# A change to a kernel

A Trainium2 kernel in raw Bass. Each change is traced through the code before it is run; then its result is given, and at the end why.

## The inputs

From the reference program:

~~~python
kernel_name = 'mk_vit_tower_cls_d1_tok_img768_r4_33856c'
~~~

The reference program's inputs, by name, type and shape:

~~~text
x: float32 [64, 224, 224, 3]
cls_tok: float32 [1, 1, 192]
L0_tok_W: float32 [3840, 192]
L0_tok_b: float32 [192]
L0_attn_ww1: float32 [2304, 192]
L0_attn_ww2: float32 [192, 768]
L0_attn_bb2: float32 [192]
L0_attn_sx1: float32 []
L0_attn_zx1: float32 []
L0_attn_sw1: float32 []
L0_attn_zw1: float32 []
L0_attn_sq: float32 []
L0_attn_zq: float32 []
L0_attn_sk: float32 []
L0_attn_zk: float32 []
L0_attn_sa: float32 []
L0_attn_za: float32 []
L0_attn_sv: float32 []
L0_attn_zv: float32 []
L0_attn_sx2: float32 []
L0_attn_zx2: float32 []
L0_attn_sw2: float32 []
L0_attn_zw2: float32 []
L0_ffn_w_in: float32 [1024, 192]
L0_ffn_g_in: float32 [192]
L0_ffn_w_out: float32 [192, 512]
L0_ffn_g_out: float32 [512]
~~~

## The kernel

This version passes the check below. Parts that the changes do not touch are left out, as marked.

~~~python
import concourse.bass as bass
from concourse import mybir
from contextlib import ExitStack
def vit_tower_kernel(nc, xt, w_tok, tok_b, cls_tok, w1t, w2t, bb2, quant, w_in_t, g_in, w_out_t, g_out,
                     h_res, x_int, z_row, out):
    fp32, bf16, i16, i32 = mybir.dt.float32, mybir.dt.bfloat16, mybir.dt.int16, mybir.dt.int32
    ALU = mybir.AluOpType
    ACT = mybir.ActivationFunctionType
    AX = mybir.AxisListType
    B, N, D = out.shape
    HEADS, DH = 12, 64
    INNER = HEADS * DH
# ... lines 13 to 18 left out
    HID = g_out.shape[0]
    PACK = 6
    LN_EPS, RMS_EPS, Q_EPS = 1e-5, 1e-6, 1e-5
    SX1, ZX1, SW1, ZW1, SQ, ZQ, SK, ZK, SA, ZA, SV, ZV, SX2, ZX2, SW2, ZW2 = range(16)
    ctx = ExitStack()
    with ctx:
        def sb(name, shape, dt):
            return ctx.enter_context(nc.sbuf_tensor(name, shape, dt))
        def sem(name):
            return ctx.enter_context(nc.semaphore(name))
        def wait(eng, s, value):
            if isinstance(value, int) and value <= 0:
                return
            eng.wait_ge(s, value)
        def wait_apart(eng, s, value):
            wait(eng, s, value)
            if not isinstance(value, int):
                eng.sem_inc(s_apart[eng.engine], 1)
        psum = ctx.enter_context(nc.psum_tensor("psum", [128, 8, 512], fp32))
        ident = sb("ident", [128, 128], bf16)
        ones = sb("ones", [128, 128], fp32)
        neg_half = sb("neg_half", [128, PACK], fp32)
# ... lines 41 to 52 left out
        goutb = sb("goutb", [128, HID], fp32)
        clsb = sb("clsb", [128, D], fp32)
        NR, NF, ND = KC * 5 * D, 4 * KC * D, 4 * D
        NX, NH = PACK * KC * 128, 2 * PACK * D
# ... lines 57 to 60 left out
        big = sb("big", [128, o_st + 3 * INNER], fp32)
# ... lines 62 to 65 left out
        hb, hp = [big[:, o_h + k * NH:o_h + (k + 1) * NH].rearrange("p (a b c) -> p a b c", a=2, b=PACK)
# ... lines 67 to 73 left out
        xb = big[:, o_xb:o_st].bitcast(bf16).rearrange("p (a b c) -> p a b c", a=2, b=PACK)
# ... lines 75 to 81 left out
        wdeq = sb("wdeq", [128, 2], fp32)
# ... lines 83 to 89 left out
        HN, NZ = HEADS * N, 224
        ex = big[:, 0:6 * HN].rearrange("p (i t h n) -> p i t h n", i=3, t=2, h=HEADS)
        zb = big[:, 6 * HN:8 * HN].rearrange("p (i h n) -> p i h n", i=2, h=HEADS)
        o_pt, n_pt = 8 * HN, 2 * HEADS * (N + 1)
# ... lines 94 to 124 left out
        s_xb = sem("x_quantised")
        s_hp = sem("h_plus_bias_ready")
        s_h1 = [sem(f"h_stored_{p}") for p in range(2)]
        s_x1 = [sem(f"x_stored_{p}") for p in range(2)]
# ... lines 129 to 137 left out
        s_pad = sem("softmax_sum_padded")
# ... lines 139 to 142 left out
        s_zrow = sem("softmax_inverse_stored")
        s_pi = sem("probs_int16_ready")
        s_pb = sem("probs_quantised")
        s_ob = sem("heads_quantised")
# ... lines 147 to 153 stand in the diff
        s_sq0 = sem("ffn_first_square")
        s_wq = sem("weights_quantised")
        s_wdeq4 = sem("weight_scales_laid_out")
        s_wsc = sem("ternary_scale_step")
        s_t3o = [sem(f"ffn_stored_{p}") for p in range(2)]
        block = ctx.enter_context(nc.Block())
        INSIDE, TOP, BOTTOM, LEFT, RIGHT = 4, 1, 7, 3, 5
        CORNERS = [(0, 2), (6, 8)]
        SEQ = [("inside", 0, k) for k in range(6)] + [("edge", 0, k) for k in range(2)] + [("corner", 0, 0)] \
# ... lines 163 to 171 stand in the diff
        def slots_in(i):
            return 3 if i == CORNER else PACK
        def emb_at(i, s):
# ... lines 175 to 179 left out
        def stores_at(i):
            return 16 * sum(5 if k == CORNER else PACK for k in range(i % 2, i + 1, 2))
        def bank_of_tile(i, s):
            return s if i < JOIN else (PACK * (i - JOIN) + s + 3) % 5
        def bank_read_at(i, s):
            if i < JOIN:
                k = i - 1 if i - 1 != CORNER or s < 2 else i - 2
                return h_at(k, s) if k >= 0 else 0
            n = PACK * (i - JOIN) + s
            return h_at(JOIN - 1, (n + 3) % 5) if n < 5 else h_at(JOIN + (n - 5) // PACK, (n - 5) % PACK)
        MIXED = (1, 4)
        def weight_of(cls, chunk):
# ... lines 192 to 195 left out
            if col == 2 and chunk in MIXED:
                return wmix[:, MIXED.index(chunk), by_row, :]
# ... lines 198 to 233 left out
        def exists(b, d):
            return 0 <= b + d < B
# ... lines 236 to 248 left out
        NT = B * N // 128
        RT = B * N - NT * 128
        NPAIR = NT // 2 + 1
        LAGS = 7
        UNROLL = 4
        h_att = h_res.rearrange("b n d -> (b n) d")
        x_rows = x_int[0:B * N, :].rearrange("(b n) d -> b n d", b=B)
        out = out.rearrange("b n d -> (b n) d")
        tin = sb("tin", [128, 2, 2, D], fp32)
        tres = sb("tres", [128, 2, 2, D], fp32)
        st3 = sb("st3", [128, 2, 2, 6], fp32)
        mv3 = sb("mv3", [128, 2, 2, 2], fp32)
        zc = sb("zc", [128, 2, 2, D], fp32)
        zi3 = sb("zi3", [128, 2, 2, D], i16)
# ... lines 263 to 270 stand in the diff
        pt = sb("pt", [128, 2, 8, 2, 2], fp32)
        wdeq4 = sb("wdeq4", [128, 2, 2], fp32)
        ft = sb("ft", [128, 4, 2, 2], fp32)
        MS, RMS, MAX, T_, A127, INV, S_ = range(7)
        def val(which, par, k, rows, n=None):
            return pt[0:rows, (par, 1 - par)[which], k, which, 0:n]
        def pair_of(t):
            def pair(lag):
                if not isinstance(t, int):
                    return 128, 2
                return (128, 2) if 0 <= t - lag < NPAIR - 1 else (RT, 1) if t - lag == NPAIR - 1 else None
            return pair
        def over_pairs(eng, step):
# ... lines 284 to 286 left out
            whole = (NPAIR - 1 - first) // UNROLL * UNROLL
# ... lines 288 to 290 left out
            for t in range(first + whole, NPAIR + LAGS):
                step(t, t % 2, t % 4)
        def pair_rows(dram, j, rows, n):
            return dram[bass.ds(j * 256, rows * n), :].rearrange("(a p) d -> p a d", p=rows)
        def loads_of(j, par):
            return 16 * ((j - par) // 2 + 1) if isinstance(j, int) else 8 * (j - par) + 16
        EARLY = 4
        def images(image_step, first, last):
            for b in range(first, last + 1):
                image_step(b, b % 2, b % 3)
# ... lines 301 to 303 left out
        def wait_added(eng, t):
            last = (256 * (t + 1) - 1) // N if t < 8 else B - 1
            for p in range(2):
                wait(eng, s_added[p], 32 * ((last - p) // 2 + 1))
# ... lines 308 to 316 left out
        def tile_rows(dram, i, s):
            kind, half, k = SEQ[i]
            far, g = divmod(s, 3)
            if kind == "inside":
                return dst_rows(dram, 2 * k + 1 + far, 1 + 4 * g, half, True)
            if k == 0:
                return dst_rows(dram, far * (GRID - 1), 1 + 4 * g, half, True)
            return dst_rows(dram, 1 + 4 * g, far * (GRID - 1), half, False)
        def corner_rows(dram):
            for c, (y, x) in enumerate([(0, 0), (0, GRID - 1), (GRID - 1, 0), (GRID - 1, GRID - 1)]):
                p0 = (c % 2) * B
                yield (p0, p0 + B, c // 2), dram[:, 1 + y * GRID + x, :]
            yield (0, B, 2), dram[:, 0, :]
        @block.sync
        def _(sp):
            for c in range(KC):
                sp.dma_start(wraw[:, c, :, :], w_tok[:, c, :, :]).then_inc(s_wraw[c], 16)
                sp.dma_start(xring[:, c, :], xt[c:c + 1, :, :].rearrange("a p n -> p (a n)")).then_inc(s_x[c], 16)
            sp.dma_start(sc[:, :], quant.partition_broadcast(128)).then_inc(s_quant, 16)
            for dst, src in ((tokb, tok_b), (bb2b, bb2), (ginb, g_in), (goutb, g_out)):
                sp.dma_start(dst[:, :], src.partition_broadcast(128)).then_inc(s_bias, 16)
            sp.dma_start(clsb[:, :], cls_tok.partition_broadcast(128)).then_inc(s_bias, 16)
            sp.wait_ge(s_stepp, 4)
            sp.dma_start(x_int[B * N:B * N + 16, :], vi[0:16, 0, 0, 0:XW].bitcast(bf16)).then_inc(s_xpad, 16)
            def load_pack(i):
                for s in range(tiles_in(i)):
                    k = i - 1 if s < tiles_in(i - 1) else i - 2
                    sp.wait_ge(s_emb, emb_at(k, s))
                    j = emb_at(i, s) - 1
                    sp.dma_start(xring[:, s, :], xt[j:j + 1, :, :].rearrange("a p n -> p (a n)")).then_inc(s_x[s], 16)
            def store_pack(i):
                sp.wait_ge(s_xb, i + 1)
                for s in range(PACK):
                    sp.dma_start(tile_rows(x_rows, i, s), xb[:, i % 2, s, :]).then_inc(s_x1[i % 2], 16)
                sp.wait_ge(s_hp, i + 1)
                for s in range(PACK):
                    sp.dma_start(tile_rows(h_res, i, s), hp[:, i % 2, s, :]).then_inc(s_h1[i % 2], 16)
            def load_xT(image):
# ... lines 355 to 394 stand in the diff
                        wait_added(sp, t + 1)
                    wait_apart(sp, s_t["zc"], t)
                    sp.dma_start(tin[0:r, oth, 0:n, :], pair_rows(h_att, t + 1, r, n)).then_inc(s_t3[oth], 16)
            images(image_step, 0, B + 4)
            wait_added(sp, 0)
            sp.dma_start(tin[:, 0, :, :], pair_rows(h_att, 0, 128, 2)).then_inc(s_t3[0], 16)
            pairs(pair_step, 0, EARLY - 1)
            over_pairs(sp, pair_step)
            for p in range(2):
# ... lines 404 to 409 stand in the diff
                par = i % 2
                if i == CORNER:
                    for rows, dst in corner_rows(x_rows):
                        act.dma_start(dst, xb[rows[0]:rows[1], par, rows[2], :]).then_inc(s_x1[par], 16)
                    for rows, dst in corner_rows(h_res):
# ... lines 415 to 422 stand in the diff
                act.dma_start(stage[0:w.shape[0], 0:w.shape[1]], w).then_inc(s_stage_in, 16)
# ... lines 424 to 432 stand in the diff
            def read_piece(b, par, n):
                kind, k, d = PIECES[n]
                if not exists(b, d):
# ... lines 436 to 439 left out
                if kind == "qk":
                    if k == 0:
                        wait(act, s_qkb, b + 2)
                    act.activation(qki[:, k, :, :], psum[:, bank, 0:2 * N]
# ... lines 444 to 446 left out
                elif kind == "v":
                    t, half = k // 2, k % 2
                    r, W = TOK[t][1], INNER // 2
                    if k == 0:
                        wait(act, s_vb, im - 1)
                    act.activation(vi[0:r, ip, t, half * W:(half + 1) * W], psum[0:r, bank, 0:W], ACT.Copy,
                                   scale=factor[F_V]).then_inc(evac[kind], 1)
                elif kind == "y":
                    if im > 1:
                        wait(act, s_added[ip], added(im, ip))
                    act.activation(att[:, ip, :, :], psum[:, bank, 0:2 * D].rearrange("p (t d) -> p t d", t=2),
                                   ACT.Copy, scale=factor[F_Y]).then_inc(evac[kind], 1)
                else:
                    if k == 0:
                        wait(act, s_ob, im - 1)
                    act.activation(oi[:, ip, 2 * k:2 * k + 2, :], psum[:, bank, 0:2 * N]
                                   .rearrange("p (c n) -> p c n", c=2), ACT.Copy,
                                   scale=factor[F_O]).then_inc(evac[kind], 1)
            act.wait_ge(s_step, CONST_STEPS)
# ... lines 466 to 469 left out
            def image_step(b, par, tri):
                n = 0
                for u in range(U1):
                    U = U1 * b + u
                    if exists(b, 0):
                        g, t, r = u // 2, u % 2, TOK[u % 2][1]
                        act.wait_ge(s_scores, U + 1)
                        wait(act, s_pi, 2 * b - 5 + t)
                        act.activation(ex[0:r, tri, t, 4 * g:4 * g + 4, :].rearrange("p (a h) n -> p a h n", a=2),
                                       psum[0:r, 2 * t:2 * t + 2, 0:2 * N]
                                       .rearrange("p a (h n) -> p a h n", h=2), ACT.Exp,
                                       scale=factor[F_EXP]).then_inc(s_exp, 1)
# ... lines 482 to 487 stand in the diff
                if at := pair(2):
                    r, n = at
                    act.wait_ge(s_t["xT_summed"], t - 1)
                    act.activation(zT3[:, par, 0:n, :, 0:r], psum[0:KH, 4, :].bitcast(i16)[:, 0:512]
                                   .rearrange("p (a c n) -> p a c n", a=2, c=2)[:, 0:n, :, 0:r], ACT.Copy)\
                       .then_inc(s_t["xT_read"], 1)
                if at := pair(5):
                    r, n = at
                    act.wait_ge(s_t["yT_summed"], t - 4)
                    act.activation(yT3[:, 0:n, :, 0:r], psum[:, 5, :].bitcast(i16)
                                   .rearrange("p (a c n) -> p a c n", a=2, c=4)[:, 0:n, :, 0:r], ACT.Copy)\
                       .then_inc(s_t["yT_read"], 1)
                if at := pair(3):
                    r, n = at
                    for a in range(n):
                        act.wait_ge(s_t["hid"], 2 * (t - 3) + a + 1)
                        act.wait_ge(s_t["dequant"], t - 2)
                        wait(act, s_t["y"], 2 * (t - 4) + a + 1)
                        act.activation(silu[0:r, a, :], psum[0:r, 2 * a + 1, :], ACT.Silu,
                                       scale=ft[0:r, (q + 2) % 4, 0, a:a + 1]).then_inc(s_t["silu"], 1)
                if at := pair(4):
                    r, n = at
                    act.wait_ge(s_t["factors"], t)
                    wait(act, s_t["yT_summed"], t - 5)
                    for a in range(n):
                        ins = act.activation(yi3[0:r, par, a, :], yg[0:r, par, a, :], ACT.Copy,
                                             scale=pt[0:r, oth, S_, 1, a:a + 1])
                    ins.then_inc(s_t["yi"], 1)
                if at := pair(1):
                    r, n = at
                    act.wait_ge(s_t["factors"], t)
                    wait(act, s_t["xT_summed"], t - 2)
                    for a in range(n):
                        ins = act.activation(zi3[0:r, oth, a, :], zc[0:r, oth, a, :], ACT.Copy,
                                             scale=pt[0:r, oth, S_, 0, a:a + 1])
                    ins.then_inc(s_t["xi"], 1)
                if at := pair(3):
                    r, n = at
# ... lines 526 to 532 stand in the diff
                        ins = act.activation(ysq[0:r, :], yy[0:r, a, :], ACT.Square,
                                             accum_out=pt[0:r, par, T_, 1, a:a + 1])
                        if a == 0:
                            ins.then_inc(s_sq0, 1)
                    if n == 1:
                        act.wait_ge(s_sq0, t - 2)
# ... lines 539 to 554 stand in the diff
            pairs(pair_step, 2, EARLY - 1)
            images(image_step, B + 4, B + 4)
            over_pairs(act, pair_step)
        @block.gpsimd
        def _(pool):
            nc.gpsimd.memset(ident[:, :], 0.0).then_inc(s_stepp, 1)
            nc.gpsimd.memset(ones[:, :], 1.0).then_inc(s_stepp, 1)
            nc.gpsimd.memset(neg_half[:, :], -0.5).then_inc(s_stepp, 1)
# ... lines 563 to 568 left out
            for count, (dst, one, two) in enumerate(folds()):
# ... lines 570 to 572 left out
                else:
                    nc.gpsimd.tensor_tensor(dst, one, two, ALU.add).then_inc(s_weffe, 1)
                pool.wait_ge(s_weffe, count + 1)
            pool.wait_ge(s_bias, 80)
            pool.wait_ge(s_step, CONST_STEPS)
            def pack_factors(i):
                par, k, s0, s1, r = i % 2, i, 0, slots_in(i), 128
                pool.wait_ge(s_mv, k + 1)
                nc.gpsimd.tensor_scalar(ve[0:r, s0:s1], mv[0:r, par, s0:s1, 1], LN_EPS, None, ALU.add)\
                    .then_inc(s_ve, 1)
                pool.wait_ge(s_ve, k + 1)
                nc.gpsimd.tensor_tensor(rstd[0:r, s0:s1], ve[0:r, s0:s1], neg_half[0:r, s0:s1], ALU.pow)\
                    .then_inc(s_rstd, 1)
                pool.wait_ge(s_rstd, k + 1)
                nc.gpsimd.tensor_scalar(rs[0:r, par, s0:s1], rstd[0:r, s0:s1], inv[0:r, SX1:SX1 + 1], None,
                                        ALU.mult).then_inc(s_rs, 1)
                if i > 1:
                    pool.wait_ge(s_h1[par], stores_at(i - 2))
                nc.gpsimd.tensor_tensor(hp[0:r, par, s0:s1, :], hb[0:r, par, s0:s1, :],
                                        bb2b[0:r, :].unsqueeze(1).to_broadcast([r, s1 - s0, D]), ALU.add)\
                    .then_inc(s_hp, 1)
            for i in range(LAST + 1):
                pack_factors(i)
            def image_step(b, par, tri):
                if b == 4:
                    for p in range(2):
                        pool.wait_ge(s_h1[p], stores_at(LAST - (LAST - p) % 2))
                if has_unit(b, -4 * U1):
                    wait_apart(pool, evac["y"], b - 3)
                    for t, (t0, r) in enumerate(TOK):
                        pool.dma_start(h_res[bass.ds(b - 4, 1), t0:t0 + r, :].rearrange("a n d -> (a n) d"),
                                       att[0:r, par, t, :], accum_op=ALU.add).then_inc(s_added[par], 16)
            def pair_step(t, par, q):
                pair, oth, g = pair_of(t), 1 - par, nc.gpsimd
                if at := pair(4):
# ... lines 608 to 617 stand in the diff
                    wait_apart(pool, s_t["mean_var"], t + 1)
                    wait_apart(pool, s_t["factors"], t - 1)
                    g.tensor_scalar(val(0, par, MS, r, n), mv3[0:r, par, 0:n, 1], 1.0 + RMS_EPS,
                                    LN_EPS * RMS_EPS, ALU.mult, ALU.add).then_inc(s_t["vareps"], 1)
                    pool.wait_ge(s_t["vareps"], t + 1)
                    g.tensor_tensor(val(0, par, RMS, r, n), val(0, par, MS, r, n), neg_half[0:r, 0:n], ALU.pow)\
                        .then_inc(s_t["x_rms"], 1)
                if at := pair(3):
                    r, n = at
                    for a in range(n):
# ... lines 628 to 634 stand in the diff
            images(image_step, B + 2, B + 2)
            pairs(pair_step, 2, EARLY - 1)
            images(image_step, B + 3, B + 3)
            over_pairs(pool, pair_step)
# ... lines 639 to 644 stand in the diff
                    .then_inc(s_weff0, 1)
            dve.wait_ge(s_quant, 16)
            n = [0]
            def const(ins):
                ins.then_inc(s_step, 1)
                n[0] += 1
                dve.wait_ge(s_step, n[0])
            const(v.reciprocal(inv[:, :], sc[:, :]))
            const(v.tensor_copy(zi[:, :], sc[:, :]))
            const(v.tensor_copy(zr[:, :], zi[:, :]))
            const(v.tensor_scalar(lo[:, :], zr[:, :], -1.0, None, ALU.mult))
            const(v.tensor_scalar(hi[:, :], zr[:, :], -1.0, 15.0, ALU.mult, ALU.add))
            def col(t, k):
                return t[:, k:k + 1]
            const(v.tensor_tensor(col(prod, 0), col(sc, SX1), col(sc, SW1), ALU.mult))
            const(v.tensor_tensor(col(fac, F_Q), col(prod, 0), col(inv, SQ), ALU.mult))
            const(v.tensor_tensor(col(fac, F_K), col(prod, 0), col(inv, SK), ALU.mult))
            const(v.tensor_tensor(col(fac, F_V), col(prod, 0), col(inv, SV), ALU.mult))
            const(v.tensor_tensor(col(prod, 1), col(sc, SQ), col(sc, SK), ALU.mult))
            const(v.tensor_scalar(col(fac, F_EXP), col(prod, 1), float(DH) ** -0.5, None, ALU.mult))
            const(v.tensor_tensor(col(prod, 2), col(sc, SA), col(sc, SV), ALU.mult))
            const(v.tensor_tensor(col(fac, F_O), col(prod, 2), col(inv, SX2), ALU.mult))
# ... lines 667 to 672 stand in the diff
            const(v.memset(ob[:, :, N:N + 1], 0.0))
            const(v.memset(pt[...], 0.0))
            const(v.memset(zti[:, :, :], 0.0))
            const(v.memset(sa_hot[:, :, :], 0.0))
            for g in range(3):
                const(v.tensor_copy(sa_hot[:, g, g:g + 1], col(sc, SA)))
# ... lines 679 to 681 left out
            def slot_stats(i, s):
                par, k = i % 2, h_at(i, s)
                if s < tiles_in(i):
                    dve.wait_ge(s_emb, emb_at(i, s))
                    v.tensor_tensor(hb[:, par, s, :], psum[:, bank_of_tile(i, s), 0:D], tokb[:, :], ALU.add)\
# ... lines 687 to 691 left out
            def quantise(i):
                par, n = i % 2, slots_in(i)
                dve.wait_ge(s_rs, i + 1)
                for s in range(n):
                    ins = v.tensor_scalar(xi[:, s, :], hb[:, par, s, :], mv[:, par, s, 0:1],
                                          rs[:, par, s:s + 1], ALU.subtract, ALU.mult)
                ins.then_inc(s_xi, 1)
                dve.wait_ge(s_xi, i + 1)
                if i > 1:
                    dve.wait_ge(s_x1[par], stores_at(i - 2))
                clip(xb[:, par, 0:n, 0:D], xi[:, 0:n, :], None, 128, ZX1)
                clip(xb[:, par, 0:n, D:XW], xi[:, 0:n, 128:D], None, 128, ZX1).then_inc(s_xb, 1)
            def pack_stats(i, s0, s1):
                if s0 == 0 and i > 1:
                    dve.wait_ge(s_hp, i - 1)
# ... lines 707 to 712 left out
                ins.then_inc(s_mv, 1)
                if i > 0:
                    quantise(i - 1)
# ... lines 716 to 722 stand in the diff
                    .then_inc(s_stage_free, 1)
                dve.wait_ge(s_stage_free, n + 1)
                v.tensor_scalar(dst, stage_i[0:rows, 0:cols], low, high, ALU.max, ALU.min).then_inc(s_wq, 1)
            def ternary_sum(k, rows, cols):
                v.tensor_reduce(wsum[0:rows, k:k + 1], stage[0:rows, 0:cols], AX.X, ALU.add,
                                apply_absolute_value=True).then_inc(s_wsum, 1)
            def ternary_scale(k, rows, cols):
                dve.wait_ge(s_wmean, k + 1)
                v.tensor_scalar(wdeq[:, k:k + 1], psum[:, 7, k:k + 1], 1.0 / (rows * cols), Q_EPS,
                                ALU.mult, ALU.max).then_inc(s_wsc, 1)
# ... lines 733 to 741 stand in the diff
                    quantise_weight(0, 128, 6 * INNER, w1b[:, :, :].rearrange("p c n -> p (c n)"),
                                    inv[:, SW1:SW1 + 1], lo[:, ZW1:ZW1 + 1], hi[:, ZW1:ZW1 + 1])
                elif n_w == 1:
                    quantise_weight(1, 128, KC * D, w2b[:, :, :].rearrange("p c n -> p (c n)"),
                                    inv[:, SW2:SW2 + 1], lo[:, ZW2:ZW2 + 1], hi[:, ZW2:ZW2 + 1])
                elif n_w == 2:
                    ternary_sum(0, KH, 4 * HID)
                elif n_w == 3:
                    ternary_scale(0, KH, 4 * HID)
                    quantise_weight(2, KH, 4 * HID, winb[:, :, :].rearrange("p c n -> p (c n)"),
                                    wsc[0:KH, 0:1], -1.0, 1.0)
                elif n_w == 4:
                    ternary_sum(1, 128, 4 * D)
# ... lines 755 to 765 stand in the diff
                step = s_t["step"]
                def factors(phase):
                    x, y = pair(1), pair(4)
                    if not x and not y:
                        return
                    if phase == 0:
# ... lines 772 to 774 left out
                        if y:
                            dve.wait_ge(s_t["y_rms"], t - 3)
                            dve.wait_ge(s_t["y_amax"], t - 3)
                        v.tensor_tensor(V(T_), V(RMS), V(MAX), ALU.mult).then_inc(step, 1)
                    elif phase == 1:
                        dve.wait_ge(step, 3 * t - 2)
                        v.tensor_scalar(V(A127), V(T_), Q_EPS, 1.0 / 127.0, ALU.max, ALU.mult).then_inc(step, 1)
# ... lines 782 to 784 left out
                    elif phase == 3:
                        dve.wait_ge(step, 3 * t)
                        v.tensor_tensor(V(S_), V(INV), V(RMS), ALU.mult).then_inc(s_t["factors"], 1)
                    else:
                        v.tensor_tensor(ft[:, q, :, :], V(A127), wdeq4[:, :, :], ALU.mult).then_inc(s_t["dequant"], 1)
                def centre(a):
                    if (at := pair(0)) and a < at[1]:
                        r, n = at
                        if a == 0:
                            dve.wait_ge(s_t["mean_var"], t + 1)
                            wait(dve, s_t["xi"], t - 1)
                        ins = v.scalar_tensor_tensor(zc[0:r, par, a, :], tin[0:r, par, a, :],
# ... lines 797 to 800 left out
                if at := pair(0):
# ... lines 802 to 806 left out
                if at := pair(0):
# ... lines 808 to 812 left out
                if at := pair(4):
                    rr, nn = at
                    dve.wait_ge(s_t["yg"], 2 * (t - 4) + nn)
                    v.tensor_reduce(val(1, par, MAX, rr, nn), yg[0:rr, par, 0:nn, :], AX.X, ALU.max,
                                    apply_absolute_value=True).then_inc(s_t["y_amax"], 1)
# ... lines 818 to 824 left out
                if at := pair(3):
                    rr, nn = at
                    for a in range(nn):
                        dve.wait_ge(s_t["silu"], 2 * (t - 3) + a + 1)
# ... lines 829 to 835 stand in the diff
                    dve.wait_ge(s_t["o_summed"], t - 4)
                    dve.wait_ge(s_t["dequant"], t - 1)
                    dve.wait_ge(s_t3b[oth], loads_of(t - 5, oth))
                    if not isinstance(t, int) or t > 6:
                        dve.wait_ge(s_t3o[oth], loads_of(t - 7, oth))
                    for a in range(n):
                        ins = v.scalar_tensor_tensor(oo[0:r, oth, a, :], psum[0:r, 6, a * D:(a + 1) * D],
                                                     ft[0:r, (q + 3) % 4, 1, a:a + 1], tres[0:r, oth, a, :],
                                                     ALU.mult, ALU.add)
                    ins.then_inc(s_t["o_ready"], 1)
                if at := pair(0):
                    r, n = at
                    dve.wait_ge(s_t["zc"], t + 1)
                    v.tensor_reduce(val(0, par, MAX, r, n), zc[0:r, par, 0:n, :], AX.X, ALU.max,
                                    apply_absolute_value=True).then_inc(s_t["amax"], 1)
            def image_step(b, par, tri):
                nxt = 1 - par
                def clip_probs(image, ip, t):
                    r = TOK[t][1]
                    dve.wait_ge(s_pi, 2 * image + t + 1)
                    wait(dve, full["o"], 3 * (image - 1))
                    clip(pT[0:r, ip, t, :, 0:N], pi[0:r, t, :, 0:N], None, r, ZA).then_inc(s_pb, 1)
                def normalise(image, ip, it, t):
# ... lines 859 to 861 left out
                    wait(dve, s_pb, 2 * image + t - 1)
                    v.tensor_tensor(pi[0:r, t, :, 0:N], ex[0:r, it, t, :, :], zb[0:r, ip, :, :],
                                    ALU.mult).then_inc(s_pi, 1)
                def clip_qk(half):
                    e = pair_base(b)
                    dve.wait_ge(evac["qk"], 6 * (b + 3))
                    wait(dve, s_scores, U1 * (e - 2))
# ... lines 869 to 873 left out
                if has_unit(b, -U1):
                    dve.wait_ge(evac["v"], 4 * b)
                    wait(dve, full["o"], 3 * (b - 3))
                    clip(vb[:, (tri + 2) % 3, :, :], vi[:, nxt, :, :], None, 128, ZV).then_inc(s_vb, 1)
                if has_unit(b, -4 * U1):
                    dve.wait_ge(evac["o"], 3 * b - 9)
                    wait(dve, full["y"], b - 4)
                    clip(ob[:, :, 0:N], oi[:, par, :, :], None, 128, ZX2).then_inc(s_ob, 1)
                if has_unit(b, -U1):
                    dve.wait_ge(s_zsum, b)
                    wait(dve, s_zti, b - 1)
                    v.transpose(zt[:, :, :].rearrange("p a b -> p (a b)"), psum[:, 4, 0:NZ]).then_inc(s_zt, 1)
                    dve.wait_ge(s_zt, b)
                    wait(dve, s_zinv, b - 1)
                    v.reciprocal(zti[:, :, 0:3], zt[:, :, 0:3]).then_inc(s_zti, 1)
                    dve.wait_ge(s_zti, b)
                    wait(dve, s_zrow, 48 * (b - 1))
                    v.transpose(zinv[:, :], zti[:, :, :].rearrange("p a b -> p (a b)")).then_inc(s_zinv, 1)
                if b == B + 1:
# ... lines 893 to 899 left out
                    normalise(b - 2, par, (tri + 1) % 3, 1)
            for i in (JOIN, LAST):
                pack_stats(i, 0, PACK - 1)
# ... lines 903 to 911 stand in the diff
            over_pairs(dve, pair_step)
        @block.tensor
        def _(pe):
            mm = nc.tensor.matmul
            def tile(i, s, cls, p0, r):
                for c in range(KC):
                    last = mm(psum[p0:p0 + r, bank_of_tile(i, s), 0:D], xring[:, s, c * 128 + p0:c * 128 + p0 + r],
                              weight_of(cls, c), start=(c == 0), stop=(c == KC - 1))
                return last
            def pack_tile(i, s):
                pe.wait_ge(s_x[s], loads_at(i, s))
                pe.wait_ge(s_h, bank_read_at(i, s))
                if i == CORNER:
                    for side, cls in enumerate(CORNERS[s]):
                        last = tile(i, s, cls, side * B, B)
# ... lines 927 to 932 stand in the diff
                    if 0 <= c < KC:
                        pe.wait_ge(s_weff0, c + 1)
                        pe.wait_ge(s_x[s], 16)
                        last = mm(psum[:, s, 0:D], xring[:, s, c * 128:(c + 1) * 128], weight_of(INSIDE, c),
                                  start=(c == 0), stop=(c == KC - 1))
                        if c == KC - 1:
                            last.then_inc(s_emb, 1)
            for i in range(1, JOIN):
                if SEQ[i] == ("edge", 0, 0):
# ... lines 942 to 949 stand in the diff
                        .then_inc(s_wmean, 1)
            def part(b, kind, k):
                if kind == "qk":
                    ch = (6 * (b % 2) + k) * 128
                    return slice(0, 128), 2 * N, w1b[:, :, ch:ch + 128], xT[:, pair_base(b) // 2 % 2, :, :, 0:N]
# ... lines 955 to 957 left out
            def projections(b, u):
# ... lines 959 to 962 left out
                pair = [(bank_of(b, n0 + i), *part(b, kind, k + i)) for i in range(2)]
                for im in (pair_base(b), pair_base(b) + 1) if kind == "qk" else (b + 1,):
                    pe.wait_ge(s_xT[im % 4], 16 * (im // 4 + 1))
                for i, (bank, rows, n, left, right) in enumerate(pair):
                    if prior := before(b, n0 + i):
                        wait(pe, evac[prior[0]], prior[1])
                    mm(psum[rows, bank, 0:n], left[:, 0], right[:, 0], start=True, stop=False)
                for i, (bank, rows, n, left, right) in enumerate(pair):
                    half = slice(i * DH, (i + 1) * DH)
                    last = mm(psum[rows, bank, 0:n], left[half, 1], right[half, 1], start=False, stop=True)
                last.then_inc(full[kind], 2)
            def out_projection(b, n):
# ... lines 975 to 978 left out
                if prior := before(b, n):
                    wait(pe, evac[prior[0]], prior[1])
# ... lines 981 to 986 left out
            def weighted_values(b, tri, n):
# ... lines 988 to 991 left out
                if prior := before(b, n):
                    wait(pe, evac[prior[0]], prior[1])
# ... lines 994 to 1003 left out
            def scores(b, par, u):
                if exists(b, 1 if u == 5 else 0):
# ... lines 1006 to 1010 left out
                    wait(pe, s_exp, U1 * b + u)
# ... lines 1012 to 1018 left out
            def sums(b, tri, u):
                for w in ((u - 2) % U1, (u - 1) % U1) if has_unit(b, u - 1) else ():
                    image, it, t, r = ((b, tri) if u else (b - 1, (tri + 2) % 3)) + (w % 2, TOK[w % 2][1])
                    pe.wait_ge(s_exp, U1 * image + w + 1)
                    if w == 0:
                        wait(pe, s_zt, image)
# ... lines 1025 to 1041 left out
            def image_step(b, par, tri):
                for u in range(U1):
                    image_slot(b, par, tri, u)
            def pair_step(t, par, q):
                pair, oth = pair_of(t), 1 - par
                if at := pair(2):
                    r, n = at
                    pe.wait_ge(s_t["xi"], t - 1)
                    wait(pe, s_t["xT_read"], t - 2)
# ... lines 1051 to 1055 left out
                    last.then_inc(s_t["xT_summed"], 1)
                if at := pair(5):
                    r, n = at
                    pe.wait_ge(s_t["yi"], t - 4)
                    wait(pe, s_t["yT_read"], t - 5)
                    dst = psum[:, 5, :].bitcast(bf16).rearrange("p (a c n) -> p a c n", a=2, c=4)
                    for a in range(n):
                        for c in range(4):
                            last = nc.tensor.transpose(dst[:, a, c, 0:r], yi3[0:r, oth, a, c * 128:(c + 1) * 128].bitcast(bf16),
                                                       ident[0:r, 0:r])
                    last.then_inc(s_t["yT_summed"], 1)
                if at := pair(3):
                    r, n = at
                    pe.wait_ge(s_t["xT_read"], t - 2)
                    for a in range(n):
                        wait(pe, s_t["y"], 2 * (t - 4) + a + 1)
                        for half in (1, 0):
                            for c in range(2):
                                last = mm(psum[0:r, 2 * a + half, :], zT3[:, oth, a, c, 0:r],
                                          winb[:, c, half * HID:(half + 1) * HID],
                                          start=(c == 0), stop=(c == 1))
                        last.then_inc(s_t["hid"], 1)
                if at := pair(5):
                    r, n = at
                    pe.wait_ge(s_t["yT_read"], t - 4)
                    wait(pe, s_t["o_ready"], t - 5)
                    for a in range(n):
                        for c in range(4):
                            last = mm(psum[0:r, 6, a * D:(a + 1) * D], yT3[:, a, c, 0:r], woutb[:, c, :],
                                      start=(c == 0), stop=(c == 3))
                    last.then_inc(s_t["o_summed"], 1)
                if (pair(5) or pair(3)) and (not isinstance(t, int) or t > EARLY):
                    for _ in range(8):
                        mm(psum[:, 7, :], zT3[:, oth, 0, 0, :], winb[:, 0, 0:HID], start=True, stop=True)
            for i in (JOIN, LAST):
                for s in range(PACK):
                    pack_tile(i, s)
# ... lines 1093 to 1099 stand in the diff
                    b = i - JOIN - 2
                    image_slot(b, b % 2, b % 3, s)
            pe.wait_ge(s_h, h_at(LAST, PACK - 1))
            images(image_step, 0, B + 2)
            pairs(pair_step, 0, 1)
            images(image_step, B + 3, B + 3)
            pairs(pair_step, 2, EARLY - 1)
            images(image_step, B + 4, B + 4)
            pe.wait_ge(evac["y"], B)
            over_pairs(pe, pair_step)
def kernel(**inputs):
# ... lines 1111 to 1114 left out
    B, IMG, _, C = x.shape
    P, G = 16, 14
    D = inputs["L0_tok_W"].shape[1]
    v = x.reshape(B, G, 2, P // 2, G, 2, P // 2, C).transpose(0, 1, 4, 2, 5, 3, 6, 7).reshape(B, G, G, 768)
    h = B // 2
# ... lines 1120 to 1149 left out
    N = G * G + 1
    h_res = nc.dram_tensor("h_res", (B, N, D), mybir.dt.float32, kind="Internal").ap()
    x_int = nc.dram_tensor("x_int", (B * N + 16, 256), mybir.dt.bfloat16, kind="Internal").ap()
# ... lines 1153 to 1157 left out
~~~

## The check

Each version is built for the chip and then run in the instruction-level simulator with its race detector on. The run must end, and the outputs must be finite and agree with the reference within bounds. A version can fail by a data race, a semaphore race, a deadlock, NaN or inf, wrong values, a read of memory that it has not written, or a refusal by the build. The simulator fills memory that was never written with NaN and refuses most reads of bytes that still belong to an earlier tile.

## Change 1, to the kernel above

~~~diff
--- before.py
+++ after.py
@@ -147,7 +147,7 @@
         s_added = [sem(f"attention_added_{p}") for p in range(2)]
         s_t = {k: sem("ffn_" + k) for k in (
             "stats", "mean_var", "zc", "amax", "vareps", "x_rms", "step", "factors", "dequant", "xi",
-            "xT_summed", "xT_read", "hid", "silu", "y", "square", "yg", "y_amax", "yms", "y_rms",
+            "xT_summed", "xT_read", "hid", "silu", "y", "square", "yg", "y_amax", "y_rms",
             "yi", "yT_summed", "yT_read", "o_summed", "o_ready")}
         s_t3 = [sem(f"ffn_in_{p}") for p in range(2)]
         s_t3b = [sem(f"ffn_residual_{p}") for p in range(2)]
@@ -163,9 +163,8 @@
             + [("inside", 1, k) for k in range(6)] + [("edge", 1, k) for k in range(2)]
         LAST = len(SEQ) - 1
         CORNER = 8
-        CONST_STEPS = 24
-        WEIGHTS = 3
-        ON_SP = LAST - 3
+        CONST_STEPS = 25
+        WEIGHTS = (3, 5, 7, 9, 11, 13)
         JOIN = LAST - 1
         def tiles_in(i):
             return 2 if i == CORNER else PACK
@@ -263,8 +262,9 @@
         zT3 = sb("zT3", [KH, 2, 2, 2, 128], bf16)
         xflat = xring[:, :, :].rearrange("p a b -> p (a b)")
         yg = xflat[:, 0:4 * HID].rearrange("p (a b c) -> p a b c", a=2, b=2)
-        silu, yy = [xflat[:, 2 * k * HID:2 * (k + 1) * HID].rearrange("p (a b) -> p a b", a=2) for k in (2, 3)]
-        ysq = sb("ysq", [128, HID], bf16)
+        silu = xflat[:, 4 * HID:6 * HID].rearrange("p (a b) -> p a b", a=2)
+        yy = big[:, o_pt + n_pt:o_pt + n_pt + 2 * (HID + 1)].rearrange("p (a b) -> p a b", a=2)
+        ysq = sb("ysq", [128, HID + 1], bf16)
         yi3 = sb("yi3", [128, 2, 2, HID], i16)
         yT3 = xflat[:, 8 * HID:8 * HID + 512].bitcast(bf16).rearrange("p (a c n) -> p a c n", a=2, c=4)
         oo = sb("oo", [128, 2, 2, D], fp32)
@@ -355,40 +355,52 @@
                 sp.dma_start_transpose(xT[:, image // 2 % 2, :, image % 2, :], x_int[image * N:image * N + NT16, :])\
                   .then_inc(s_xT[image % 4], 16)
             def image_step(b, par, tri):
-                if b == 1:
+                if b == 2:
                     for p in range(2):
                         sp.wait_ge(s_h1[p], stores_at(LAST - (LAST - p) % 2))
                         sp.wait_ge(s_x1[p], stores_at(LAST - (LAST - p) % 2))
                 if exists(b, 4):
                     wait_apart(sp, full["v"], 4 * (b + 1))
                     load_xT(b + 4)
+                if b == 0:
+                    store_pack(JOIN)
                 if has_unit(b, -U1):
                     wait_apart(sp, s_zinv, b)
                     wait_apart(sp, s_zb, 48 * (b - 1))
                     for g in range(3):
                         sp.dma_start(z_row[g, :, :], zinv[g:128:32, 0:N]).then_inc(s_zrow, 16)
                     wait_apart(sp, s_zrow, 48 * b)
+                    if b == 1:
+                        sp.wait_ge(s_xb, LAST + 1)
+                        sp.wait_ge(s_hp, LAST + 1)
                     wait_apart(sp, s_pi, 2 * b - 4)
                     for g in range(3):
                         sp.dma_start(zb[:, 1 - par, 4 * g:4 * g + 4, :].rearrange("p h n -> p (h n)"),
                                      z_row[g, :, :].rearrange("h n -> (h n)").partition_broadcast(128))\
                           .then_inc(s_zb, 16)
-            for i in range(1, JOIN):
+                if b == 1:
+                    store_pack(LAST)
+            for i in range(1, JOIN - 1):
                 load_pack(i)
             for i in (CORNER - 1, CORNER):
                 sp.wait_ge(s_x1[i % 2], stores_at(i))
             sp.wait_ge(s_xpad, 16)
             for image in range(2):
                 load_xT(image)
-            load_pack(JOIN)
-            store_pack(ON_SP)
-            load_pack(LAST)
+            for i in range(JOIN - 1, LAST + 1):
+                load_pack(i)
             for image in range(2, 4):
                 load_xT(image)
-            for i in range(ON_SP + 1, LAST + 1):
-                store_pack(i)
             def pair_step(t, par, q):
                 pair, oth = pair_of(t), 1 - par
+                if pair(4) or pair(6):
+                    wait_apart(sp, s_t["o_ready"], min(t - 5, NPAIR) if isinstance(t, int) else t - 5)
+                if at := pair(4):
+                    r, n = at
+                    sp.dma_start(tres[0:r, par, 0:n, :], pair_rows(h_att, t - 4, r, n)).then_inc(s_t3b[par], 16)
+                if at := pair(6):
+                    r, n = at
+                    sp.dma_start(pair_rows(out, t - 6, r, n), oo[0:r, par, 0:n, :]).then_inc(s_t3o[par], 16)
                 if at := pair(-1):
                     r, n = at
                     if isinstance(t, int):
@@ -404,6 +416,10 @@
                 sp.wait_ge(s_t3o[p], loads_of(NPAIR - 1 - (NPAIR - 1 - p) % 2, p))
         @block.scalar
         def _(act):
+            def store_tile(i, s):
+                par = i % 2
+                act.dma_start(tile_rows(x_rows, i, s), xb[:, par, s, :]).then_inc(s_x1[par], 16)
+                act.dma_start(tile_rows(h_res, i, s), hp[:, par, s, :]).then_inc(s_h1[par], 16)
             def store_pack(i):
                 act.wait_ge(s_xb, i + 1)
                 act.wait_ge(s_hp, i + 1)
@@ -415,8 +431,7 @@
                         act.dma_start(dst, hp[rows[0]:rows[1], par, rows[2], :]).then_inc(s_h1[par], 16)
                     return
                 for s in range(PACK):
-                    act.dma_start(tile_rows(x_rows, i, s), xb[:, par, s, :]).then_inc(s_x1[par], 16)
-                    act.dma_start(tile_rows(h_res, i, s), hp[:, par, s, :]).then_inc(s_h1[par], 16)
+                    store_tile(i, s)
             def load_weight(n):
                 w = (w1t, w2t, w_in_t, w_out_t)[n]
                 wait(act, s_stage_free, n)
@@ -424,9 +439,9 @@
             act.wait_ge(s_weffe, FOLDS)
             act.wait_ge(s_weff0, KC)
             load_weight(0)
-            for i in range(ON_SP):
-                if i - WEIGHTS in (0, 1, 3):
-                    load_weight((0, 1, 3).index(i - WEIGHTS) + 1)
+            for i in range(JOIN - 2):
+                if i in (WEIGHTS[0], WEIGHTS[1], WEIGHTS[3]):
+                    load_weight((0, 1, 3).index(WEIGHTS.index(i)) + 1)
                 store_pack(i)
             def added(image, par):
                 return 32 * ((image - par) // 2) if isinstance(image, int) else 16 * (image - par)
@@ -482,6 +497,11 @@
                     for _ in SLOTS[u]:
                         read_piece(b, par, n)
                         n += 1
+                    if b < 0:
+                        if u == 0:
+                            act.wait_ge(s_xb, JOIN + b + 1)
+                            act.wait_ge(s_hp, JOIN + b + 1)
+                        store_tile(JOIN + b, u)
             act.wait_ge(s_stage_free, 4)
             def pair_step(t, par, q):
                 pair, oth = pair_of(t), 1 - par
@@ -526,7 +546,7 @@
                     for a in range(n):
                         act.wait_ge(s_t["y"], 2 * (t - 3) + a + 1)
                         if a == 0:
-                            wait(act, s_t["yms"], t - 4)
+                            wait(act, s_t["y_rms"], t - 4)
                             wait(act, s_t["square"], t - 3)
                         else:
                             act.wait_ge(s_sq0, t - 2)
@@ -539,16 +559,6 @@
                         act.sem_inc(s_t["square"], 1)
                     else:
                         ins.then_inc(s_t["square"], 1)
-                if pair(4) or pair(6):
-                    wait(act, s_t["o_ready"], min(t - 5, NPAIR) if isinstance(t, int) else t - 5)
-                if at := pair(4):
-                    r, n = at
-                    if isinstance(t, int):
-                        wait_added(act, t - 4)
-                    act.dma_start(tres[0:r, par, 0:n, :], pair_rows(h_att, t - 4, r, n)).then_inc(s_t3b[par], 16)
-                if at := pair(6):
-                    r, n = at
-                    act.dma_start(pair_rows(out, t - 6, r, n), oo[0:r, par, 0:n, :]).then_inc(s_t3o[par], 16)
             images(image_step, -2, B + 2)
             pairs(pair_step, 0, 1)
             images(image_step, B + 3, B + 3)
@@ -608,10 +618,7 @@
                     r, n = at
                     wait_apart(pool, s_t["square"], t - 3)
                     wait_apart(pool, s_t["factors"], t - 2)
-                    g.tensor_scalar(val(1, par, MS, r, n), val(1, par, T_, r, n), 1.0 / HID, RMS_EPS,
-                                    ALU.mult, ALU.add).then_inc(s_t["yms"], 1)
-                    pool.wait_ge(s_t["yms"], t - 3)
-                    g.tensor_tensor(val(1, par, RMS, r, n), val(1, par, MS, r, n), neg_half[0:r, 0:n], ALU.pow)\
+                    g.tensor_tensor(val(1, par, RMS, r, n), val(1, par, T_, r, n), neg_half[0:r, 0:n], ALU.pow)\
                         .then_inc(s_t["y_rms"], 1)
                 if at := pair(0):
                     r, n = at
@@ -628,7 +635,7 @@
                         pool.wait_ge(s_t["y"], 2 * (t - 3) + a + 1)
                         if a == 0:
                             wait(pool, s_t["yi"], t - 4)
-                        g.tensor_tensor(yg[0:r, oth, a, :], yy[0:r, a, :], goutb[0:r, :], ALU.mult)\
+                        g.tensor_tensor(yg[0:r, oth, a, :], yy[0:r, a, 0:HID], goutb[0:r, :], ALU.mult)\
                             .then_inc(s_t["yg"], 1)
             images(image_step, -2, B + 1)
             pairs(pair_step, 0, 1)
@@ -639,6 +646,7 @@
         @block.vector
         def _(dve):
             v = nc.vector
+            v.memset(psum[:, 4, N:NZ], 1.0).then_inc(s_pad, 1)
             for c in range(KC):
                 dve.wait_ge(s_wraw[c], 16)
                 v.tensor_reduce(weff[:, 0, c, :], wraw[:, c, :, :].rearrange("p k d -> p d k"), AX.X, ALU.add)\
@@ -667,6 +675,7 @@
             const(v.tensor_tensor(col(fac, F_Y), col(sc, SX2), col(sc, SW2), ALU.mult))
             dve.wait_ge(s_bias, 80)
             dve.wait_ge(s_stepp, 5)
+            const(v.tensor_scalar(goutb[:, :], goutb[:, :], float(HID) ** 0.5, None, ALU.mult))
             const(v.memset(fac[:, 6:8], 0.0))
             const(v.memset(prod[:, 3:8], 0.0))
             const(v.memset(qkb[:, :, :, :, N:N + 1], 0.0))
@@ -716,7 +725,7 @@
             def pack_step(i):
                 pack_stats(i, 0, slots_in(i))
                 pack_rest(i)
-            for i in range(WEIGHTS):
+            for i in range(WEIGHTS[0]):
                 pack_step(i)
             def quantise_weight(n, rows, cols, dst, scale, low, high):
                 v.tensor_scalar(stage_i[0:rows, 0:cols], stage[0:rows, 0:cols], scale, None, ALU.mult)\
@@ -733,9 +742,11 @@
                 dve.wait_ge(s_wsc, 2 * k + 1)
                 v.reciprocal(wsc[:, k:k + 1], wdeq[:, k:k + 1]).then_inc(s_wsc, 1)
                 dve.wait_ge(s_wsc, 2 * k + 2)
-            for i in range(WEIGHTS, JOIN):
-                n_w = i - WEIGHTS
+            for i in range(WEIGHTS[0], JOIN):
                 pack_step(i)
+                if i not in WEIGHTS:
+                    continue
+                n_w = WEIGHTS.index(i)
                 if n_w in (0, 1, 2, 4):
                     dve.wait_ge(s_stage_in, 16 * ((0, 1, 2, 4).index(n_w) + 1))
                 if n_w == 0:
@@ -755,11 +766,11 @@
                 elif n_w == 5:
                     ternary_scale(1, 128, 4 * D)
                     quantise_weight(3, 128, 4 * D, woutb[:, :, :].rearrange("p c n -> p (c n)"), wsc[:, 1:2], -1.0, 1.0)
-            dve.wait_ge(s_wq, 4)
-            for k in range(2):
-                v.tensor_copy(wdeq4[:, k, :], wdeq[:, k:k + 1].to_broadcast([128, 2])).then_inc(s_wdeq4, 1)
-            dve.wait_ge(s_wdeq4, 2)
-            v.memset(psum[:, 4, N:NZ], 1.0).then_inc(s_pad, 1)
+                    dve.wait_ge(s_wq, 4)
+                    for k in range(2):
+                        v.tensor_copy(wdeq4[:, k, :], wdeq[:, k:k + 1].to_broadcast([128, 2])).then_inc(s_wdeq4, 1)
+                    v.memset(yy[:, :, HID:HID + 1], (HID * RMS_EPS) ** 0.5).then_inc(s_wdeq4, 1)
+                    dve.wait_ge(s_wdeq4, 3)
             def pair_step(t, par, q):
                 pair, oth = pair_of(t), 1 - par
                 V = lambda k: pt[:, oth, k, :, :]
@@ -829,7 +840,7 @@
                         wait(dve, s_t["yg"], 2 * (t - 4) + a + 1)
                         if a == 0:
                             wait(dve, s_t["square"], t - 3)
-                        v.scalar_tensor_tensor(yy[0:rr, a, :], psum[0:rr, 2 * a, :], ft[0:rr, (q + 2) % 4, 0, a:a + 1],
+                        v.scalar_tensor_tensor(yy[0:rr, a, 0:HID], psum[0:rr, 2 * a, :], ft[0:rr, (q + 2) % 4, 0, a:a + 1],
                                                silu[0:rr, a, :], ALU.mult, ALU.mult).then_inc(s_t["y"], 1)
                 if at := pair(5):
                     r, n = at
@@ -903,9 +914,14 @@
                 images(image_step, i - JOIN - 2, i - JOIN - 2)
                 pack_stats(i, PACK - 1, PACK)
                 pack_rest(i)
+            images(image_step, 0, 0)
             dve.wait_ge(s_xb, LAST)
             quantise(LAST)
-            images(image_step, 0, B + 2)
+            images(image_step, 1, 1)
+            for p in range(2):
+                dve.wait_ge(s_h1[p], stores_at(LAST - (LAST - p) % 2))
+                dve.wait_ge(s_x1[p], stores_at(LAST - (LAST - p) % 2))
+            images(image_step, 2, B + 2)
             pairs(pair_step, 1, 2)
             images(image_step, B + 3, B + 3)
             pairs(pair_step, 3, EARLY - 1)
@@ -927,6 +943,7 @@
                 else:
                     last = tile(i, s, class_of(i, s), 0, 128)
                 last.then_inc(s_emb, 1)
+            pe.wait_ge(s_pad, 1)
             for d in range(PACK + KC - 1):
                 for s in range(PACK):
                     c = d - s
@@ -942,8 +959,8 @@
                     pe.wait_ge(s_weffe, FOLDS)
                 for s in range(tiles_in(i)):
                     pack_tile(i, s)
-                if i - WEIGHTS in (3, 5):
-                    k = (i - WEIGHTS - 3) // 2
+                if i + 1 in (WEIGHTS[3], WEIGHTS[5]):
+                    k = (WEIGHTS.index(i + 1) - 3) // 2
                     rows = KH if k == 0 else 128
                     pe.wait_ge(s_wsum, k + 1)
                     mm(psum[:, 7, k:k + 1], ones[0:rows, :], wsum[0:rows, k:k + 1], start=True, stop=True)\
@@ -1093,7 +1110,6 @@
                     if i == JOIN and s == 0:
                         pe.wait_ge(s_wq, 4)
                         pe.wait_ge(s_wsc, 4)
-                        pe.wait_ge(s_pad, 1)
                         pe.wait_ge(s_h, h_at(JOIN - 1, PACK - 1))
                     if i == LAST and s == PACK - 1:
                         pe.wait_ge(s_h, h_at(LAST, 2))
~~~

### Trace

1. The hunks in order.
 - `s_t` loses "yms".
 - `CONST_STEPS` goes 24 to 25, `WEIGHTS` becomes a tuple, and `ON_SP` goes.
 - `yy` moves from `xflat` to `big[o_pt+n_pt ...]` with HID+1 columns. `ysq` grows by one bf16 column.
 - SP: the h/x wait moves to b == 2, `store_pack(JOIN)` runs at b == 0 and `store_pack(LAST)` at b == 1. Loads are regrouped. tres loads and out stores move here from ACT.
 - ACT: `store_tile` is added, packs 0..JOIN-3 are stored by the loop, and JOIN-2 and JOIN-1 are stored inside image steps -2 and -1. The square waits on `y_rms`.
 - Pool: one pow replaces scale plus pow. `yg` reads `yy[..., 0:HID]`.
 - DVE: the psum bank 4 memset goes first, goutb is scaled by sqrt(HID), the weight schedule changes, and the yy pad memset and wdeq4 run at n_w == 5. `quantise(LAST)` moves after image 0, and waits on stores come before image 2.
 - PE: the `s_pad` wait goes first, and the mean matmul moves to `i + 1 in (WEIGHTS[3], WEIGHTS[5])`.

2. Constants. SEQ has 6+2+1+6+2 = 17 entries, so LAST = 16 and JOIN = 15. One const is added (goutb), and 24 becomes 25. ACT and Pool wait on `CONST_STEPS`, so they see the scaled goutb. The const follows `s_bias` 80, which covers five bias DMAs of 16, so goutb is loaded first. The only other printed goutb reader is Pool's yg.

3. RMS algebra. Old: (sum/HID + eps)^-0.5. New: (sum over HID+1 columns)^-0.5, where the last column holds sqrt(HID*eps), giving (sum + HID*eps)^-0.5 = HID^-0.5 times the old value. Does anything else use RMS for y? yg now carries HID^0.5, so MAX is HID^0.5 larger. T_ = RMS*MAX is unchanged, A127 and INV are unchanged, and S_ = INV*RMS is HID^-0.5 of the old, applied to the larger yg. The product is unchanged. The square reads `yy[0:r, a, :]`, HID+1 wide, and writes `ysq[0:r, :]`, also HID+1, so the shapes match.
 On partial rows, pt was zeroed and T_ for y is written for r rows only. The pow covers those r rows, so no 0^-0.5 arises.

4. T_ reuse. ACT writes `pt[par, T_, 1]` through accum_out; `val(1, par, ...)` uses index 1-par. At t, ACT pair(3) writes pt[par_t, T_, 1]; Pool pair(4) at t+1 reads pt[1-par_{t+1}] = pt[par_t]. That agrees. DVE phase 0 writes `V(T_)` at pt[oth, T_] over both halves, after `y_rms >= t-3`. At t pair(4) is y pair t-4, whose y_rms count is t-3, so Pool's read of T_ precedes the overwrite. Could ACT's next write at t+2 (same parity) race? It waits on `y_rms >= t-4`, in its own terms the pow of pair t-5, which is the previous user of that slot (pair t-3, minus two). DVE's phase 0 write of T_ and its phase 1 read for that slot happened at step t-1. Pair t-3 at step t writes pt[par_t], and DVE at step t-1 wrote pt[1-par_{t-1}] = pt[par_t]. Old code waited only on yms too, so ordering with DVE must come from elsewhere: ACT pair(4) and pair(1) at step t wait for `factors >= t`, which DVE step t-1 raises after phase 3. Those blocks come before the square in ACT's order. Closed.
 In the opening and closing steps: the `y_rms` count rises once per pair as yms did, so the value carries over.

5. MS half for y is no longer written; does anything read pt[.., MS, 1]? Printed readers are Pool's x pow only, and pt is zeroed by a const. Fine. Pool's pow writes pt[1-par, RMS, 1], while DVE reads V(RMS) of the earlier user. The `wait_apart(pool, s_t["factors"], t - 2)` line is unchanged and was also ahead of the RMS write before. Pool formerly went through yms and DVE's readers finished in `factors` of step t-2: slot oth at step t was last used at step t-2, the factors value after step t-2 being t-2 when first step is 1. That agrees with "act waits factors >= t" for step t-1's... pair(1) at step t on ACT needs the factors of DVE step t itself, pt[oth]. So DVE step t gives factors = t, and step t-2 gives t-2. Pool's wait is exact. This corrects step 4: ACT's factors >= t covers DVE step t, so also step t-1. The conclusion is the same.

6. yy in `big`. It sits at o_pt+n_pt = 8*HN + 2*12*(N+1); with N = 197, HN = 2364, so 18912 + 4752 = 23664. It is 2*(HID+1) columns. D is 128..256; `x_int` rows are 256 and `D:XW` takes xi[128:D], so D = 192 and XW = 256. HID from yi3 in four chunks of 128 is 512, so yy spans 23664..24690.
 What lies in big? NX = 6*KC*128, NH = 12*192 = 2304. KC is 6 (768/128), so NX = 4608; NR = 6*5*192 = 5760, NF = 4608, ND = 768. o_xb..o_st is bf16 of 2*6*256 = 3072 values, or 1536 fp32; then staging is 3*768 = 2304 at o_st. The offsets are left out. big's end is o_st+2304, which must be at least the sum of its regions.
 `stage_i` probably lies there, at o_st. The yy pad memset at n_w == 5 occurs after the last `quantise_weight`, with `s_wq >= 4`. That placement suggests yy overlaps the staging area. The pad columns are written by DVE after DVE's own reads of stage, and ACT's last stage load is complete by `s_stage_in`. The memset follows `s_wq` 4, so the region is dead if it is stage. Whether yy also touches hb, hp or xb, still live for packs 13 to 16, rests on left-out offsets.
 A plausibility sum: pT ends at 23664, where yy's 1026 columns start, and the earlier pieces (ex, zb) live under the same big before LAST is stored. o_st is among the unseen offsets.

7. ex, zb and pT overlap the embedding buffers: this is what the new DVE and SP waits guard. Per image slot ex is 4728 columns. Pack LAST is quantised after DVE image 0. Before, `quantise(LAST)` came before image 0 and SP waited at b == 1 on all h/x stores, before zb's load at b == 1. Now SP's zb load at b == 1 happens after `s_xb >= 17` and `s_hp >= 17`, but before the stores of LAST. zb slot at b = 1 is `1 - par` = 0: big[14184:16548]. It must lie over buffers dead after quantise and hp, such as hb, rather than over hp/xb. Slot 1 is written at b = 2, which now follows the store waits. These waits fit buffers laid out by liveness: hb dead once xb and hp are ready; hp and xb dead once stored.
 Is `s_xb` 17 reached without a cycle? SP at b == 1 waits `s_xb` 17, DVE runs `quantise(LAST)` after image 0, and SP's earlier `s_zinv >= 1` comes from DVE's image 1 (`has_unit(b,-U1)` at b = 1 waits `s_zsum >= 1`). SP waits s_zinv 1 first, and DVE gets to image 1 after quantise(LAST). DVE's image 1 normalise needs `s_zb`? normalise at b uses image b-2, whose line 859-861 waits are unseen, so image 1 has none; SP issues zb at b = 1 after `s_zinv` 1 and `s_pi >= -2`, so it is free. No cycle.

8. DVE's waits after image 1: `s_h1` and `s_x1` for LAST. stores at LAST: SP's `store_pack(LAST)` at the end of b == 1 needs xb/hp 17 and nothing from DVE image 2. For LAST-1 = 15, SP's b == 0 `store_pack(JOIN)` needs `s_xb >= 16`, `s_hp >= 16`. `quantise(15)` is in pack_rest(LAST), before DVE's image 0. Fine. SP's b == 0 begins with `wait full["v"], 4` from PE's projections, which need evac by ACT and xT of image 1. SP loaded images 0..3 before. Does load_xT(2), (3) depend on stores of later packs? "half" 0 packs end at 8 and half 1 is 9..16. SP waits for x1 only through CORNER before images 0, 1 and loads 2, 3 with no further wait, as before. Which images a half covers shows at `B` unseen; h = B//2, with edge and inside of half 0 covering images 0..h-1. dst_rows is left out. Images 4.. are loaded from b = 0 with `exists(b,4)`: load_xT(4) at b = 0.

9. When must x1 of packs 9..16 be complete for load_xT(4+b)? Before: SP waited at b == 1 ahead of load_xT(5), so load_xT(4) at b == 0 ran before that wait. Now the wait is at b == 2, ahead of load_xT(6), while load_xT(5) at b == 1 is issued first, and JOIN's stores come after load_xT(4). If half 0 held images 0..B/2-1, load_xT(4) was safe for its own image's rows with B/2 >= 5 and load_xT(5) needs B/2 >= 6 for its own. Partition arithmetic: a tile has 128 rows; `dst_rows(dram, y, 1+4*g, half, True)` names four positions for a half's images, 3 groups g covering columns 1..12, so 128 = 4*h and h = 32. B = 64, and corner packs use 2*B = 128 partitions, which agrees. Images 0..31 are in half 0, so image 5 is safe. load_xT reads NT16 rows, 208 from 5*197, spilling 11 rows into the next image only; fine below 31.
 Image 31 spills into 32, loaded long after b == 2.

10. Other users of the old waits. Pool at b == 4 waits h1 complete itself. tres loads: ACT used `wait_added(act, t-4)` for integer t; SP's new block has none. SP runs `wait_added(sp, 0)` before the pair steps, and pair_step t < 8 waits `wait_added(sp, t+1)` before the tin load, so by step t the sums for pair t, then t-4, are already awaited. Closed. The late integer t past the loop: added is complete for B-1 by an earlier wait; the dynamic body has none either, since UNROLL begins at 4+ after `t+1` pairs; for t < 8 or above, unseen `first` decides, as for tin.

11. SP order: step t waits `o_ready >= t-5`, then tres, then out, then `zc` and tin of t+1. Cycle? tin for t+1 now waits on o_ready of pair t-6. DVE step t's centre needs tin t, loaded at SP step t-1 after o_ready t-6. DVE issues o_ready for pair t-5 at step t, so t-6 counts is pair t-7, done in DVE step t-2. No cycle. tres slot par at step t holds pair t-4; previous reader is pair t-6, o_ready count t-5. Exact. out store of pair t-6 needs count t-5. Exact. `oo[par]` for pair t-6 has parity of t; DVE writes oo[oth] for t-5. Match. At t = 4, o_ready -1 is skipped by `wait`. `wait_apart` handles register values, and SP passes `eng.engine`, as it does for zc.
 At the tail, SP's steps run to NPAIR+LAGS, and over_pairs(sp) starts after pairs 0..3; pair(4) starts at t = 4. Good.

12. Embedding pipeline. ACT stores packs 0..12, then 13 and 14 in image steps -2, -1, u = 0..5: u has U1 = 6 values and PACK = 6 tiles. `s_xb >= 14` at b = -2: quantise(13) runs in pack_step(14). Good. b = -1: quantise(14) runs in pack_stats(15, 0, 5) at JOIN. DVE does images -2 after pack_stats(JOIN,0,5), so that is available. xb slot reuse: quantise(15) waits `s_x1` of 13, from ACT image -2, u to 5; those read pieces need PE image slots for s up to 2 during pack JOIN. PE at LAST s = 5 waits `s_h` of LAST,2. DVE's pack_stats(LAST, 0, 5) has quantise(15) inside (`if i > 0` at s0 == 0 or the end, partly unseen) before images -1. ACT's image -2 pieces need PE's image slots, not DVE's image -2. No cycle.

13. Weights. WEIGHTS steps 3,5,7,9,11,13. ACT loads weight 1 at i = 3 before store_pack(3), weight 2 at i = 5, weight 3 at i = 9, each waiting `s_stage_free` n. s_stage_free 1 comes from DVE's n_w 0 after pack_step(3). ACT at i = 3 blocks with pack 3 unstored; pack_step(3) calls quantise(2), which waits stores of 0. Fine. i = 5: stage_free 2 at n_w 1 after pack_step(5), quantise(4) waits stores of pack 2: done. i = 9: stage_free 3 at n_w 3 after pack_step(9), quantise(8) waits stores of 6: done. Pool's hp for 8 waits the same; pack_stats(9) waits `s_hp >= 8`. Fine.
 PE mean: after pack_tile i = 8 (i+1 = 9), waits `s_wsum` 1 from DVE n_w 2 at i = 7 after pack_step(7). PE tiles of pack 8 need DVE reads of pack 7 at most. Fine. DVE n_w 3 at i = 9 waits `s_wmean` 1. Second: PE after i = 12, `s_wsum` 2 from n_w 4 at i = 11. Good. PSUM bank 7 is written by PE and read by DVE with semaphores.

14. `s_pad`: psum[:,4,197:224] memset first. Packs then use bank 4 in columns 0:192, since D = 192. PE's start matmul clears bits, not data, so 197:224 stays 1.0. Bank conflict: PE now waits `s_pad` before its first matmul. Do any tiles before JOIN use bank 4 beyond D? bank_of_tile writes 0:D. The transpose reads 0:NZ in images. The memset is fp32, legal. Do read pieces or projections use bank 4 to 394 columns? They did after JOIN, before too.

15. Const on goutb is an in-place tensor_scalar, legal. The yy fp32 memset is legal. `wdeq4` wait 3 replaces 2. ACT's square read of the yy pad is ordered through `s_t["y"]` from DVE. Is the yy pad overwritten in the image phase? pT ends exactly at 23664 and yy starts there; no printed writer lies beyond except staging. If o_st is below 23664, stage is dead. The sum NR+NF+ND = 11136, hb+hp = 9216, xb = 1536 gives about 21888 plus xi and stats squares; with xi i16 (6*192/2 = 576) this is 22464, or NX in the first region. All put o_st below or close to 23664, with end 24768 on the first sum with xi, over 24690 by 78. It fits.

16. The riskiest access is yy inside `big`; `dve.wait_ge(s_wq, 4)` before the pad memset closes it so far as the printed lines show, with o_st unseen. The next is SP's zb load before LAST's stores, guarded by `s_xb`/`s_hp` 17. DVE's `clip_probs` into pT over hp is guarded by the waits before image 2, and image 0 and 1 writes of ex (ACT, tri 0 and 1, big[0:9456]) lie over the early `wraw`/`weff` area. ACT writes ex slot 2 at b = 2 with only chained order, since `s_pi >= 2*2-5+t` is at most 0 there and `wait` skips it, but its columns 9456..14184 cover at most hb under the sum above. No fault was found; the forecast is a pass.

Verdict before the run: it passes the check (chance of passing: 66 in 100).

### Result

The version passed the check. It also gave the right result on a Trainium2 chip.

## Why change 1 passed

A near version failed with a data race:

~~~text
PsumBankConflict: PSUM bank conflict (core 0): DVE WRITE(psum) and the earlier PE WRITE(psum) both use PSUM bank 4, partitions 0-31, and nothing orders them: the earlier instruction is PE instruction #521 and engine DVE is only synchronized with PE instructions through #494.
Prior Instruction I-10682 :  PE Matmult out=[dt.float32@psum_set+2048:[[4096, 128], [1, 192]]] in=[dt.float32@big_set+6144:[[24768, 128], [1, 192]], dt.float32@big_set+14464:[[24768, 128], [1, 128]]] start_tensor_calc=False stop_tensor_calc=False tile_size=(128, 128) tile_position=(0, 0) 
[cut]
~~~

From that version to this one:

~~~diff
--- before.py
+++ after.py
@@ -647,4 +647,5 @@
         def _(dve):
             v = nc.vector
+            v.memset(psum[:, 4, N:NZ], 1.0).then_inc(s_pad, 1)
             for c in range(KC):
                 dve.wait_ge(s_wraw[c], 16)
@@ -771,5 +772,4 @@
                     v.memset(yy[:, :, HID:HID + 1], (HID * RMS_EPS) ** 0.5).then_inc(s_wdeq4, 1)
                     dve.wait_ge(s_wdeq4, 3)
-                    v.memset(psum[:, 4, N:NZ], 1.0).then_inc(s_pad, 1)
             def pair_step(t, par, q):
                 pair, oth = pair_of(t), 1 - par
@@ -944,4 +944,5 @@
                     last = tile(i, s, class_of(i, s), 0, 128)
                 last.then_inc(s_emb, 1)
+            pe.wait_ge(s_pad, 1)
             for d in range(PACK + KC - 1):
                 for s in range(PACK):
@@ -1110,5 +1111,4 @@
                         pe.wait_ge(s_wq, 4)
                         pe.wait_ge(s_wsc, 4)
-                        pe.wait_ge(s_pad, 1)
                         pe.wait_ge(s_h, h_at(JOIN - 1, PACK - 1))
                     if i == LAST and s == PACK - 1:
~~~

The risky access is the DVE write `v.memset(psum[:, 4, N:NZ], 1.0)` in PSUM bank 4, which PE also uses for embedding tiles (`psum[:, s, 0:D]` with s = 4, then `bank_of_tile`). The columns are disjoint, 197 to 223 against 0 to 191, but the PSUM page makes the bank and 32-partition quadrant the unit: two engines there at once collide, whatever the columns.

Here the memset is DVE's first instruction and raises `s_pad`. PE's `pe.wait_ge(s_pad, 1)` stands before its first matmul, so every PE write to bank 4 follows the memset. Later matmuls with `start=True` write only their own columns, and the page says the flag clears bits, not data, so the ones survive.

In the near version the memset stood after `dve.wait_ge(s_wdeq4, 3)`, in the `n_w == 5` branch at i = 13, while PE went on with tiles; its `s_pad` wait came only at JOIN, slot 0. That wait holds back later PE work but does not make DVE wait for PE writes already issued. The message says so: DVE was synchronized through PE #494, and the conflicting bank 4 matmul was #521, with 192 columns. The two moved lines are the whole difference. The message and the page agree.

The trace in hindsight. The forecast was right. Step 14 decided it: PE "waits `s_pad` before its first matmul", and the start flag "clears bits, not data". It asked the bank question but did not follow why the late position would race. Its closing answer, that projections used bank 4 to 394 columns ("They did after JOIN, before too"), has no printed support, since `bank_of` is left out; such writes would have covered the ones.

False in step 4: that `factors >= t` is what "DVE step t-1 raises after phase 3". DVE step t raises it, as phase 3's wait for `step` at 3*t shows; step 5 corrected this and the conclusion stands. Step 3 is also wrong that T_ for y is written for r rows only, since DVE's phase 0 writes `V(T_)` on all 128 partitions; the pow still reads only the r rows.

Steps 6, 7, 15 and 16 rest on left-out offsets of `big`; step 15's layout sum is a guess. Its total of 24768 agrees with the row size of `big` in the message, but its term "hb+hp = 9216" is false: two regions of NH = 2304 make 4608. The message puts the tile's 128-column operand, a slice of `xring`, in `big` at 14464, and `xring`'s NX = 4608 makes up the difference. Step 16's "cover at most hb" misses `xring` for the same reason. Steps 8 and 12 rest partly on unseen waits and `dst_rows`. They also disagree: step 8 puts `quantise(15)` after the last slot of pack LAST, while step 12 puts `quantise(14)` and `quantise(15)` in the calls for slots 0 to 4. Step 12 is the false one: the quantise follows the `s_mv` increment, which Pool counts once per pack and takes to mean that all the slots are ready. The pass settles the overlap and ordering doubts for the simulator; the chip run gave the right result too.

To carry over. When a write by one engine into a PSUM bank that PE also uses is moved, check order in both directions by bank and quadrant, not by columns: a wait that holds PE's later matmuls does not order the write after those already issued.
